# A change to a kernel

A Trainium2 kernel in raw Bass. Each change is traced through the code before it is run; then its result is given, and at the end why.

## The inputs

The reference program's inputs, by name, type and shape:

~~~text
L0_attn_a_x: float32 [2, 1024, 128]
L0_attn_a_Wq: float32 [128, 128]
L0_attn_a_bq: float32 [128]
L0_attn_a_Wk: float32 [128, 128]
L0_attn_a_bk: float32 [128]
L0_attn_a_Wv: float32 [128, 128]
L0_attn_a_bv: float32 [128]
L0_attn_a_Wo: float32 [128, 128]
L0_attn_a_bo: float32 [128]
L0_attn_b_Wq: float32 [128, 128]
L0_attn_b_bq: float32 [128]
L0_attn_b_Wk: float32 [128, 128]
L0_attn_b_bk: float32 [128]
L0_attn_b_Wv: float32 [128, 128]
L0_attn_b_bv: float32 [128]
L0_attn_b_Wo: float32 [128, 128]
L0_attn_b_bo: float32 [128]
L0_ffn_gate_w: float32 [64, 128]
L0_ffn_gate_bias: float32 [64]
L0_ffn_eg_w: float32 [64, 64, 128]
L0_ffn_eu_w: float32 [64, 64, 128]
L0_ffn_ed_w: float32 [64, 128, 64]
L0_ffn_sg_w: float32 [128, 128]
L0_ffn_su_w: float32 [128, 128]
L0_ffn_sd_w: float32 [128, 128]
~~~

## The kernel

This version passes the check below. Parts that the changes do not touch are left out, as marked.

~~~python
from contextlib import ExitStack
import concourse.bass as bass
from concourse import mybir
F32 = mybir.dt.float32
BF16 = mybir.dt.bfloat16
F16 = mybir.dt.float16
I32 = mybir.dt.int32
U32 = mybir.dt.uint32
ACT = mybir.ActivationFunctionType
ALU = mybir.AluOpType
AX = mybir.AxisListType
P = 128
B, S, C = 2, 1024, 128
NT = B * S // P
TB = S // P
H, HD = 16, 8
HG = 4
G = H // HG
NG = B * G
CH = 512
# ... lines 21 to 31 left out
SCALE = float(HD) ** -0.5
class Env:
    pass
def semaphore(nc, env, name):
# ... lines 36 to 40 left out
    env.semaphores = []
def layer_norm(nc, ctx, env, tag):
    sb = lambda n, s: ctx.enter_context(nc.sbuf_tensor(f"{tag}_{n}", s, F32))
# ... lines 44 to 49 left out
    w.step, w.var_ready, w.sd_ready, w.xn_ready, w.turned, w.copied = (semaphore(nc, env, f"{tag}_{n}") for n in (
        "step", "var_ready", "sd_ready", "xn_ready", "turned", "copied"))
    return w
def norm_vector(dve, env, w):
# ... lines 54 to 63 left out
    dve.tensor_tensor(w.r1[:, :], w.r0[:, :], w.r0[:, :], ALU.mult).then_inc(w.step, 1)
    dve.wait_ge(w.step, 2 * NT + 2)
    dve.scalar_tensor_tensor(w.r1[:, :], w.r1[:, :], -0.5, w.ve[:, :], ALU.mult, ALU.mult).then_inc(w.step, 1)
    dve.wait_ge(w.step, 2 * NT + 3)
    dve.scalar_tensor_tensor(w.rstd[:, :], w.r1[:, :], 1.5, w.r0[:, :], ALU.add, ALU.mult).then_inc(w.step, 1)
    dve.wait_ge(w.step, 2 * NT + 4)
    for t in range(NT):
        dve.tensor_scalar(w.xn[:, t, :], env.x[:, t, :], w.mv[:, t, 0:1], w.rstd[:, t:t + 1],
                          ALU.subtract, ALU.mult).then_inc(w.xn_ready, 1)
# ... lines 73 to 85 left out
def project_qkv(nc, env, tag, first):
    with ExitStack() as ctx:
        sb = lambda n, s, d: ctx.enter_context(nc.sbuf_tensor(f"{tag}_{n}", s, d))
        sem = lambda n: semaphore(nc, env, f"{tag}_{n}")
# ... lines 90 to 95 left out
        mm_done, v_done, full_ready, high_ready, rest_ready, mid_ready, low_ready, v_out = map(sem, (
            "mm_done", "v_done", "full_ready", "high_ready", "rest_ready", "mid_ready", "low_ready", "v_out"))
        constants_set = sem("constants_set")
# ... lines 99 to 102 left out
        def _(pe):
# ... lines 104 to 110 left out
            for n, (w, c) in enumerate(ORDER):
# ... lines 112 to 120 left out
        def _(act):
# ... lines 122 to 126 left out
            for n, (w, c) in enumerate(ORDER):
# ... lines 128 to 138 left out
        def _(dve):
            norm_vector(dve, env, norm)
            def low(n):
# ... lines 142 to 144 left out
                dve.tensor_tensor(part[:, w, LOW[w], cs], rest[:, n % 4, :], part[:, w, MID[w], cs], ALU.subtract).then_inc(low_ready, 1)
            for n, (w, c) in enumerate(ORDER):
                cs = slice(c * CH, (c + 1) * CH)
                dve.wait_ge(high_ready, n + 1)
                dve.tensor_tensor(rest[:, n % 4, :], full[:, n % 4, :], part[:, w, HIGH[w], cs], ALU.subtract).then_inc(rest_ready, 1)
                if n:
                    low(n - 1)
            low(len(ORDER) - 1)
# ... lines 153 to 160 left out
        def _(sp):
            for b in range(B):
                for w in range(2):
                    sp.wait_ge(low_ready, (2 * b + w + 1) * NC // B)
                    for g in range(G):
                        sp.dma_start(env.stack[w, b * G + g].rearrange("s r t -> r s t"),
                                     part[32 * g:32 * g + 32, w, :, b * S:(b + 1) * S]).then_inc(env.stored[b], 16)
                if b == 0:
                    sp.wait_ge(env.stored[0], STORES)
# ... lines 170 to 177 left out
            if first:
                pool.drain()
                for t, a, b in ZERO_ROWS[4:]:
                    pool.memset(env.stacks[t][a:b, :, :].bitcast(U32), 0).then_inc(constants_set, 1)
                pool.drain()
                for k in range(3):
                    pool.memset(env.ks[k][MAXROW:P, :, :], 1.0).then_inc(constants_set, 1)
                pool.drain()
                for k in range(3):
                    pool.memset(env.vg[k][:, :, :, :], 1.0).then_inc(constants_set, 1)
                pool.wait_ge(constants_set, 6 + len(ZERO_ROWS) - 4)
def load_group(sp, env, n, k):
    for slot, slots, *part in RUNS:
        for t, w in ((env.qs[k], 0), (env.ks[k], 1)):
            sp.dma_start(t[slot * HD:(slot + slots) * HD, :, :].rearrange("p j t -> p (j t)"),
                         env.stackn[w, n, part[w] * HD:(part[w] + slots) * HD, :]).then_inc(env.loaded[k], 16)
def attend_full(nc, env, tag):
    STEPS = 2 * TB
    FREE = 2
    FREE_SC = 3
    ONE = 1
    AHEAD = 4
    NS = 4 * STEPS
    with ExitStack() as ctx:
        sb = lambda n, s, d: ctx.enter_context(nc.sbuf_tensor(f"{tag}_{n}", s, d))
        ps = lambda n, s, d: ctx.enter_context(nc.psum_tensor(f"{tag}_{n}", s, d))
        sem = lambda n: semaphore(nc, env, f"{tag}_{n}")
        qs, ks, vg, loaded = env.qs, env.ks, env.vg, env.loaded
        prob = [sb(f"prob{i}", [P, 2, CH], F32) for i in range(4)]
        mx = [sb(f"mx{i}", [P, HG * TB, 2], F32) for i in range(3)]
        m1 = sb("m1", [P, HG * TB], F32)
        m2 = sb("m2", [P, HG * TB], F32)
        mparts = sb("mparts", [P, 3, HG * TB], BF16)
        mt = sb("mt", [3 * HG * TB, P], BF16)
        sc = [ps(f"sc{i}", [P, CH], F32) for i in range(3)]
        st = [ps(f"st{i}", [P, 2, CH], F32) for i in range(2)]
        pv = ps("pv", [P, CH], F32)
        (cleared, v_ready, sc_done, red_done, m_step, turned, m_copied, max_ready,
         st_done, exp_done, pv_done, u_out) = map(sem, (
            "cleared", "v_ready", "sc_done", "red_done", "m_step", "turned", "m_copied",
# ... lines 218 to 230 stand in the diff
        def turn_bank(k):
            return sc_bank((k + 1) % 3, TURN_TILE)[:, :].bitcast(BF16)[0:3 * HG * TB, 0:P]
        def score_blocks(s, k, nxt, nxt2):
            if s < STEPS - AHEAD:
                return [(1, (k + 1) % 3, s + AHEAD)] if nxt else []
            return [(2, (k + 2) % 3, s - (STEPS - AHEAD))] if nxt2 else []
        @block.sync
        def _(sp):
            def max_rows(n, k):
                sp.wait_ge(m_copied, n + 1)
                sp.sem_inc(env.sp_passed, 1)
                for i in range(3):
                    sp.dma_start(qs[k][MAXROW + i:MAXROW + i + 1, :, :].rearrange("p j t -> p (j t)"),
                                 mt[HG * TB * i:HG * TB * (i + 1), :]).then_inc(max_ready, 16)
            load_group(sp, env, 1, 1)
            sp.wait_ge(env.stored[1], STORES)
            for q in range(RAW_RING):
                split_load(sp, weights, q)
            max_rows(0, 0)
            def stage(r, k, nxt, nxt2):
                n = r * 3 + k
                if nxt2:
                    sp.wait_ge(st_done, ONE + n * 2 * STEPS)
                    sp.sem_inc(env.sp_passed, 1)
# ... lines 255 to 262 stand in the diff
                pool.tensor_copy(vg[k][:, :, :, 0:HD],
                                 env.vn[:, bass.ds(n, 1), :, :].rearrange("p o t (j d) -> p (o t) j d", j=HG)
                                 ).then_inc(v_ready, 1)
# ... lines 266 to 271 stand in the diff
                    pool.sem_inc(env.pool_passed, 1)
                    pool.memset(qs[(k + 2) % 3][MAXROW:MAXROW + 3, :, :].bitcast(U32), 0).then_inc(cleared, 1)
                    pool.wait_ge(cleared, n + 1)
                if nxt:
# ... lines 276 to 283 stand in the diff
                i = 4 * blk + part
                j, qt, h = i // 2 // TB, i // 2 % TB, i % 2
                pe.wait_ge(red_done, n * NS + i + 1)
                if i == TURN_TILE and not (isinstance(n, int) and n == 0):
                    pe.wait_ge(m_copied, n)
                pe.matmul(sc_bank(k, i)[:, :], qs[k][:, j, qt * P:(qt + 1) * P], ks[k][:, j, h * CH:(h + 1) * CH],
                          start=True, stop=True).then_inc(sc_done, 1)
            def transposed(n, k, s, pr):
                qh, kc = s // TB, s % TB
                pe.wait_ge(exp_done, n * 2 * STEPS + 2 * s + pr + 1)
                for h in range(2):
                    j = 2 * pr + h
                    mm = pe.matmul(st[pr][:, h, :], ks[k][:, j, kc * P:(kc + 1) * P],
                                   qs[k][:, j, qh * CH:(qh + 1) * CH], start=True, stop=True)
                mm.then_inc(st_done, 1)
            def weigh(n, k, s):
                qh, kc = s // TB, s % TB
                pe.wait_ge(exp_done, FREE + n * 2 * STEPS + 2 * s + 2)
                if kc == 0:
                    pe.wait_ge(u_out, ONE + n * 2 + qh)
                for j in range(HG):
                    mm = pe.matmul(pv[32 * j:32 * j + 32, :], vg[k][:, kc, j, :],
                                   prob[(2 * s + j // 2) % 4][:, j % 2, :], start=kc == 0, stop=kc == TB - 1)
                mm.then_inc(pv_done, 1)
            def turn_max(n, k, more):
                pe.wait_ge(m_step, 5 * n + 5)
                if more:
                    pe.wait_ge(red_done, (n + 1) * NS + TURN_TILE + 1)
                pe.transpose(turn_bank(k), mparts[:, :, :].rearrange("p a m -> p (a m)"),
                             env.ident16[:, :]).then_inc(turned, 1)
            pe.sem_inc(st_done, ONE)
            pe.sem_inc(pv_done, ONE)
            for n in range(2):
                pe.wait_ge(loaded[n], LOADS)
                for blk in range(STEPS if n == 0 else AHEAD):
                    if n == 1 and 4 * blk == TURN_TILE:
                        turn_max(0, 0, True)
                    for part in range(4):
                        score(n, n, blk, part)
            pe.wait_ge(max_ready, 48)
            transposed(0, 0, 0, 0)
            transposed(0, 0, 0, 1)
            def stage(r, k, nxt, nxt2):
                n = r * 3 + k
                pe.wait_ge(v_ready, n + 1)
                for s in range(STEPS):
                    if s == STEPS - AHEAD and nxt2:
                        pe.wait_ge(loaded[(k + 2) % 3], (r + (k + 2) // 3) * LOADS + LOADS)
                        pe.wait_ge(cleared, n + 1)
                    if s == STEPS - 1 and nxt:
                        pe.wait_ge(max_ready, 48 * n + 96)
                    blocks = score_blocks(s, k, nxt, nxt2)
                    for part in range(4):
                        for off, kk, blk in blocks:
                            score(n + off, kk, blk, part)
                        if part < 2:
                            if s < STEPS - 1:
                                transposed(n, k, s + 1, part)
                            elif nxt:
                                transposed(n + 1, (k + 1) % 3, 0, part)
                        if part == 2:
# ... lines 345 to 351 stand in the diff
            def copy_max(n, k):
                act.wait_ge(turned, n + 1)
                if not (isinstance(n, int) and n == 0):
                    act.wait_ge(max_ready, n * 48)
                act.copy(mt[:, :], turn_bank(k)).then_inc(m_copied, 1)
            def exponential(n, s, pr):
                e = 2 * s + pr
                act.wait_ge(st_done, ONE + n * 2 * STEPS + e + 1)
                act.activation(prob[e % 4][:, :, :].rearrange("p a c -> p (a c)"),
                               st[pr][:, :, :].rearrange("p a c -> p (a c)"), ACT.Exp,
                               scale=SCALE).then_inc(exp_done, 1)
            def sums_out(n, half):
                act.wait_ge(pv_done, ONE + n * STEPS + TB * (half + 1))
                act.copy(env.u[:, bass.ds(n, 1), half * CH:(half + 1) * CH].rearrange("p o c -> p (o c)"),
                         pv[:, :]).then_inc(u_out, 1)
            act.sem_inc(u_out, ONE)
            copy_max(0, 0)
            for pr in range(2):
                exponential(0, 0, pr)
            def stage(r, k, nxt, nxt2):
                n = r * 3 + k
                for s in range(STEPS):
                    act.wait_ge(pv_done, ONE + n * STEPS + s)
                    if s == TB:
                        sums_out(n, 0)
                    for pr in range(2):
                        if s < STEPS - 1:
                            exponential(n, s + 1, pr)
                        elif nxt:
                            exponential(n + 1, 0, pr)
                        if s == STEPS - 1 and pr == 1:
# ... lines 383 to 389 stand in the diff
            def reduce_block(n, k, blk):
                for i in range(4 * blk, 4 * blk + 4):
                    dve.wait_ge(sc_done, n * NS + i + 1)
                    dve.tensor_reduce(mx[k][:, i // 2, i % 2:i % 2 + 1], sc_bank(k, i)[:, :], AX.X, ALU.max).then_inc(red_done, 1)
            def cut_max(n, k):
                dve.wait_ge(red_done, FREE_SC + (n + 1) * NS)
                dve.tensor_reduce(m1[:, :], mx[k][:, :, :], AX.X, ALU.max, negate=True).then_inc(m_step, 1)
                if not (isinstance(n, int) and n == 0):
                    dve.wait_ge(turned, n)
                dve.wait_ge(m_step, 5 * n + 1)
                dve.tensor_copy(mparts[:, 0, :], m1[:, :]).then_inc(m_step, 1)
                dve.wait_ge(m_step, 5 * n + 2)
                dve.tensor_tensor(m2[:, :], m1[:, :], mparts[:, 0, :], ALU.subtract).then_inc(m_step, 1)
                dve.wait_ge(m_step, 5 * n + 3)
                dve.tensor_copy(mparts[:, 1, :], m2[:, :]).then_inc(m_step, 1)
                dve.wait_ge(m_step, 5 * n + 4)
                dve.tensor_tensor(mparts[:, 2, :], m2[:, :], mparts[:, 1, :], ALU.subtract).then_inc(m_step, 1)
            for blk in range(STEPS):
                reduce_block(0, 0, blk)
            cut_max(0, 0)
            for blk in range(AHEAD):
# ... lines 411 to 423 stand in the diff
    ONE = 1
    AHEAD = 4
    TURN = 0
    W2 = 2 * BAND
    with ExitStack() as ctx:
        sb = lambda n, s, d: ctx.enter_context(nc.sbuf_tensor(f"{tag}_{n}", s, d))
        ps = lambda n, s, d: ctx.enter_context(nc.psum_tensor(f"{tag}_{n}", s, d))
        sem = lambda n: semaphore(nc, env, f"{tag}_{n}")
        qs, ks, vg, loaded = env.qs, env.ks, env.vg, env.loaded
        prob = [sb(f"prob{i}", [P, W2], F32) for i in range(4)]
        m1 = [sb(f"m1{i}", [P, HG, TB], F32) for i in range(3)]
        m2 = sb("m2", [P, HG * TB], F32)
        mparts = sb("mparts", [P, 3, HG * TB], BF16)
        mt = sb("mt", [3 * HG * TB, P], BF16)
        sc = [ps(f"sc{i}", [P, W2], F32) for i in range(2)]
        st = [ps(f"st{i}", [P, W2], F32) for i in range(3)]
        pv = [ps(f"pv{i}", [P, CH], F32) for i in range(2)]
        turn = ps("turn", [P, 2 * CH], BF16)
        (cleared, v_ready, sc_done, red_done, m_step, turned, m_copied, max_ready,
         st_done, exp_done, pv_done, u_out) = map(sem, (
            "cleared", "v_ready", "sc_done", "red_done", "m_step", "turned", "m_copied",
            "max_ready", "st_done", "exp_done", "pv_done", "u_out"))
        block = ctx.enter_context(nc.Block())
        mask_q, mask_q0, mask_k = env.masks
        LOOPED = 6
        def stages(eng, stage):
            with eng.Fori(0, LOOPED // 3) as i:
                for k in range(3):
                    stage(i, k, True, True)
            stage(LOOPED // 3, 0, True, False)
            stage(LOOPED // 3, 1, False, False)
        def score_blocks(s, k, nxt, nxt2):
            if s < STEPS - AHEAD:
                return [(1, (k + 1) % 3, s + AHEAD)] if nxt else []
            return [(2, (k + 2) % 3, s - (STEPS - AHEAD))] if nxt2 else []
        @block.sync
        def _(sp):
            def max_rows(n, k):
                sp.wait_ge(m_copied, n + 1)
# ... lines 463 to 468 left out
            sp.wait_ge(env.stored[1], STORES)
            def stage(r, k, nxt, nxt2):
                n = r * 3 + k
                if nxt2:
                    sp.wait_ge(st_done, ONE + n * 2 * STEPS)
                    sp.sem_inc(env.sp_passed, 1)
                    load_group(sp, env, n + 2, (k + 2) % 3)
                if nxt:
                    max_rows(n + 1, (k + 1) % 3)
            stages(sp, stage)
        @block.gpsimd
        def _(pool):
            def copy_v(n, k):
                pool.tensor_copy(vg[k][:, :, :, 0:HD],
                                 env.vn[:, bass.ds(n, 1), :, :].rearrange("p o t (j d) -> p (o t) j d", j=HG)
                                 ).then_inc(v_ready, 1)
            copy_v(0, 0)
            def stage(r, k, nxt, nxt2):
                n = r * 3 + k
                if nxt2:
                    pool.wait_ge(st_done, ONE + n * 2 * STEPS)
                    pool.wait_ge(v_ready, n + 1)
                    pool.sem_inc(env.pool_passed, 1)
                    pool.memset(qs[(k + 2) % 3][MAXROW:MAXROW + 3, :, :].bitcast(U32), 0).then_inc(cleared, 1)
                    pool.wait_ge(cleared, n + 1)
                if nxt:
                    pool.wait_ge(pv_done, ONE + n * STEPS)
                    pool.sem_inc(env.pool_passed, 1)
                    copy_v(n + 1, (k + 1) % 3)
            stages(pool, stage)
        @block.tensor
        def _(pe):
# ... lines 501 to 537 left out
            def stage(r, k, nxt, nxt2):
                n = r * 3 + k
                pe.wait_ge(max_ready, 48 * n + 48)
                pe.wait_ge(v_ready, n + 1)
                for s in range(STEPS):
                    width = BAND if s < STEPS - 1 else P
                    if s == STEPS - AHEAD and nxt2:
                        pe.wait_ge(loaded[(k + 2) % 3], (r + (k + 2) // 3) * LOADS + LOADS)
                        pe.wait_ge(cleared, n + 1)
                    for pr in range(2):
                        e = 2 * s + pr
                        bank = st[(k + e) % 3]
                        pe.wait_ge(exp_done, n * 2 * STEPS + e + 1)
                        pe.matmul(bank[:, :], env.ident16[:, :], mask_k[:, :], start=True, stop=True)
                        for h in range(2):
                            j = 2 * pr + h
                            mm = pe.matmul(bank[:, h * BAND:h * BAND + width], ks[k][:, j, s * P:(s + 1) * P],
                                           qs[k][:, j, s * P:s * P + width], start=False, stop=True,
                                           skip_group_check=True)
                        mm.then_inc(st_done, 1)
                    for off, kk, qt in score_blocks(s, k, nxt, nxt2):
                        scores(n + off, kk, qt)
                    if s:
                        weigh(n, k, s - 1)
                    if s == STEPS - AHEAD + TURN and nxt:
                        turn_max(n + 1)
                weigh(n, k, STEPS - 1)
            stages(pe, stage)
        @block.scalar
        def _(act):
# ... lines 568 to 575 left out
            def stage(r, k, nxt, nxt2):
                n = r * 3 + k
                for s in range(STEPS):
                    if s >= 2:
                        act.wait_ge(pv_done, ONE + n * STEPS + s - 1)
                    for pr in range(2):
                        e = 2 * s + pr
                        act.wait_ge(st_done, ONE + n * 2 * STEPS + e + 1)
                        act.activation(prob[e % 4][:, :], st[(k + e) % 3][:, :], ACT.Exp,
                                       scale=SCALE).then_inc(exp_done, 1)
                    if s in (TB // 2, STEPS - 1):
                        half = 0 if s == TB // 2 else 1
                        act.wait_ge(pv_done, ONE + n * STEPS + TB // 2 * (half + 1))
                        act.copy(env.u[:, bass.ds(n, 1), half * CH:(half + 1) * CH].rearrange("p o c -> p (o c)"),
                                 pv[half][:, :]).then_inc(u_out, 1)
                    if s == STEPS - AHEAD + TURN and nxt:
                        copy_max(n + 1)
            stages(act, stage)
        @block.vector
        def _(dve):
            dve.sem_inc(red_done, FREE_SC)
            def reduce_tile(n, k, qt):
                for pr in range(2):
                    dve.wait_ge(sc_done, n * 2 * STEPS + 2 * qt + pr + 1)
                    dve.tensor_reduce(m1[k][:, 2 * pr:2 * pr + 2, qt], sc[pr][:, :].rearrange("p (h r) -> p h r", h=2),
                                      AX.X, ALU.max, negate=True).then_inc(red_done, 1)
            def cut_max(n, k):
# ... lines 603 to 608 left out
                dve.tensor_tensor(m2[:, :], m, mparts[:, 0, :], ALU.subtract).then_inc(m_step, 1)
# ... lines 610 to 612 left out
                dve.tensor_tensor(mparts[:, 2, :], m2[:, :], mparts[:, 1, :], ALU.subtract).then_inc(m_step, 1)
# ... lines 614 to 618 left out
            def stage(r, k, nxt, nxt2):
                n = r * 3 + k
                for s in range(STEPS):
                    for off, kk, qt in score_blocks(s, k, nxt, nxt2):
                        reduce_tile(n + off, kk, qt)
                        if qt == STEPS - 1:
                            cut_max(n + off, kk)
            stages(dve, stage)
def project_out(nc, env, tag):
    with ExitStack() as ctx:
        sb = lambda n, s, d: ctx.enter_context(nc.sbuf_tensor(f"{tag}_{n}", s, d))
        ps = lambda n, s, d: ctx.enter_context(nc.psum_tensor(f"{tag}_{n}", s, d))
        sem = lambda n: semaphore(nc, env, f"{tag}_{n}")
# ... lines 632 to 638 left out
        ut_done, rden_ready, att_ready, at_done, attT_ready, out_done, xb_ready, x_ready = map(sem, (
# ... lines 640 to 677 left out
        def _(dve):
# ... lines 679 to 682 left out
            def divide(t):
# ... lines 684 to 689 left out
                dve.tensor_tensor(att[:, t % 2, :].rearrange("p (h i) -> p h i", h=H), heads[:, :, 0:HD],
                                  rden[:, t, :].rearrange("p (h i) -> p h i", i=1).to_broadcast([P, H, HD]),
                                  ALU.mult).then_inc(att_ready, 1)
# ... lines 693 to 702 left out
def set_up(nc, env, d):
    with ExitStack() as ctx:
        sem = lambda n: semaphore(nc, env, f"setup_{n}")
        loaded, made, rows_set = map(sem, ("loaded", "made", "rows_set"))
# ... lines 707 to 745 left out
            mq, mq0, mk = env.masks
            for m in (mq, mq0):
                keep(m, -1, 1, -1)
            keep(mk, 0, 1, -1)
            pool.wait_ge(made, 10)
            for m in (mq, mq0):
                keep(m, WIN, -1, 1)
            keep(mk, WIN - 1, -1, 1)
            pool.wait_ge(made, 13)
            keep(mq0, -WIN, 1, 0)
            pool.wait_ge(made, 14)
            for m in (env.fresh, env.fresh_groups):
                pool.memset(m[:, :, :], 1.0).then_inc(made, 1)
            pool.wait_ge(made, 16)
            for m in (env.fresh, env.fresh_groups):
                pool.memset(m[:, :, 0:1], 0.0).then_inc(made, 1)
            pool.wait_ge(made, 18)
def attention(nc, env, a, tag, attend, first=False):
    env.wqk, env.bqk, env.wv, env.bv, env.wo, env.bo = a.wqk, a.bqk, a.wv, a.bv, a.wo, a.bo
    with ExitStack() as ctx:
        sb = lambda n, s, d: ctx.enter_context(nc.sbuf_tensor(f"{tag}_{n}", s, d))
        env.u = sb("u", [P, NG, S], F32)
        env.loaded = [semaphore(nc, env, f"{tag}_loaded{i}") for i in range(3)]
        env.stored = [semaphore(nc, env, f"{tag}_stored{b}") for b in range(B)]
        env.q_cleared = semaphore(nc, env, f"{tag}_q_cleared")
        env.vn = sb("vn", [P, NG, TB, HG * HD], F32)
        with ExitStack() as c2:
            env.xnT = c2.enter_context(nc.sbuf_tensor(f"{tag}_xnT", [P, B * S], F32))
            project_qkv(nc, env, tag + "qkv", first)
        attend(nc, env, tag + "att")
        project_out(nc, env, tag + "out")
    end_of_layer(nc, env)
E, GROUPS, TOPG, TOPK = 64, 8, 4, 6
SHARED = 2
PAIRS = (E + SHARED) // 2
ROWS = SHARED + E
EXP_BITS = 0x7F800000
HALF_TOP = 2.0 ** 14
PIECE = 11
PIECES = [(i, j) for i in range(3) for j in range(0, PAIRS, PIECE)]
# ... lines 786 to 846 stand in the diff
    dve.tensor_scalar(w.pow2[:, :].bitcast(I32), w.pow2[:, :].bitcast(I32), EXP_BITS, None,
                      ALU.bitwise_and).then_inc(w.step, 1)
    dve.wait_ge(w.step, 2)
    dve.tensor_scalar(w.pow2[:, :], w.pow2[:, :], 2.0 ** -60, 1.0 / HALF_TOP, ALU.max, ALU.mult).then_inc(w.step, 1)
    dve.wait_ge(w.step, 3)
    dve.reciprocal(w.scale[:, :], w.pow2[:, :]).then_inc(w.step, 1)
    dve.tensor_copy(env.unscale[:, 0:3], w.pow2[:, :]).then_inc(w.step, 1)
    dve.wait_ge(w.step, 5)
    dve.tensor_tensor(env.unscale[:, 3:4], w.scale[:, 0:1], w.scale[:, 1:2], ALU.mult).then_inc(w.step, 1)
    dve.wait_ge(w.step, 6)
    dve.tensor_scalar(env.unscale[:, 3:4], env.unscale[:, 3:4], 2.0 ** -29, None, ALU.mult).then_inc(w.step, 1)
    dve.tensor_scalar(env.unscale[:, 4:5], env.unscale[:, 0:1], env.unscale[:, 1:2], 2.0 ** 29,
# ... lines 859 to 876 stand in the diff
        sb = lambda n, s, t: ctx.enter_context(nc.sbuf_tensor(f"{tag}_{n}", s, t))
        ps = lambda n, s, t: ctx.enter_context(nc.psum_tensor(f"{tag}_{n}", s, t))
        sem = lambda n: semaphore(nc, env, f"{tag}_{n}")
        sc, masked, weighted = (sb(n, [P, NT, E], F32) for n in ("sc", "masked", "weighted"))
        gs = sb("gs", [P, NT, GROUPS], F32)
        gsel = sb("gsel", [P, NT, GROUPS], F32)
        total = sb("total", [P, NT], F32)
        inv = sb("inv", [P, NT], F32)
        lg = [ps(f"lg{i}", [P, 4, E], F32) for i in range(NC)]
        lg_done, sig_ready, step, masked_ready, inv_ready, weighted_ready = map(sem, (
            "lg_done", "sig_ready", "step", "masked_ready", "inv_ready", "weighted_ready"))
        xh_ready, xl_ready = map(sem, ("xh_ready", "xl_ready"))
        def picker(name, n):
            w = Env()
            w.top8 = sb(name + "_top8", [P, NT, 8], F32)
            w.above = sb(name + "_above", [P, NT, 8], F32)
            w.quota = sb(name + "_quota", [P, NT], F32)
            w.gt, w.eq, w.rank, w.keep = (sb(f"{name}_{m}", [P, NT, n], BF16) for m in ("gt", "eq", "rank", "keep"))
            return w
        of_groups, of_experts = picker("groups", GROUPS), picker("experts", E)
        norm = layer_norm(nc, ctx, env, tag + "ln")
        block = ctx.enter_context(nc.Block())
        @block.tensor
        def _(pe):
            norm_tensor(pe, env, norm)
            for c in range(NC):
                pe.wait_ge(norm.copied, c + 1)
                for t in range(4):
                    tile = (4 * c + t) * P
                    mm = pe.matmul(lg[c][:, t, :], env.xnT[:, tile:tile + P], env.gate[:, :], start=True, stop=True)
                mm.then_inc(lg_done, 1)
        @block.scalar
        def _(act):
            norm_scalar(act, env, norm)
            for c in range(NC):
                act.wait_ge(lg_done, c + 1)
                act.activation(sc[:, 4 * c:4 * c + 4, :], lg[c][:, :, :], ACT.Sigmoid).then_inc(sig_ready, 1)
            for c in range(NC):
                cs = slice(c * CH, (c + 1) * CH)
                act.copy(env.xh[:, cs], env.xnT[:, cs]).then_inc(xh_ready, 1)
        @block.gpsimd
        def _(pool):
            for c in range(NC):
                cs = slice(c * CH, (c + 1) * CH)
                pool.wait_ge(xh_ready, c + 1)
                pool.tensor_tensor(env.xl[:, cs], env.xnT[:, cs], env.xh[:, cs], ALU.subtract).then_inc(xl_ready, 1)
            pool.wait_ge(xl_ready, NC)
            pool.wait_ge(inv_ready, 1)
            pool.tensor_tensor(weighted[:, :, :], masked[:, :, :],
                               inv[:, :].rearrange("p (t o) -> p t o", o=1).to_broadcast([P, NT, E]),
                               ALU.mult).then_inc(weighted_ready, 1)
# ... lines 928 to 932 left out
        def _(dve):
# ... lines 934 to 937 left out
            def done(ins):
# ... lines 939 to 944 left out
            def pick(w, values, n, k, fresh):
# ... lines 946 to 949 left out
                done(dve.tensor_tensor(w.eq[:, :, :], values[:, :, :], wide(kth, n), ALU.is_equal))
                goes_on(dve.tensor_reduce(w.quota[:, :], w.above[:, :, 0:k], AX.X, ALU.add))
                flat = lambda a: a[:, :, :].rearrange("p t e -> p (t e)")
                done(dve.tensor_tensor_scan(flat(w.rank), flat(fresh), flat(w.eq), 0.0, ALU.mult, ALU.add))
                done(dve.tensor_scalar(w.quota[:, :], w.quota[:, :], -1.0, float(k), ALU.mult, ALU.add))
                done(dve.tensor_tensor(w.keep[:, :, :], w.rank[:, :, :], wide(w.quota[:, :], n), ALU.is_le))
                done(dve.tensor_tensor(w.keep[:, :, :], w.keep[:, :, :], w.eq[:, :, :], ALU.mult))
                done(dve.tensor_tensor(w.keep[:, :, :], w.keep[:, :, :], w.gt[:, :, :], ALU.add))
# ... lines 958 to 964 left out
            done(dve.tensor_reduce(gs[:, :, :], sc[:, :, :].rearrange("p t (g e) -> p t g e", g=GROUPS), AX.X, ALU.max))
# ... lines 966 to 968 left out
            done(dve.tensor_copy(gsel[:, :, :], of_groups.keep[:, :, :]))
            dve.tensor_tensor(square(masked), square(sc), gsel[:, :, :].rearrange(
                "p t (g o) -> p t g o", o=1).to_broadcast([P, NT, GROUPS, GROUPS]), ALU.mult).then_inc(masked_ready, 1)
            dve.wait_ge(masked_ready, 1)
            best(of_experts, masked)
            done(dve.tensor_reduce(total[:, :], of_experts.top8[:, :, 0:TOPK], AX.X, ALU.add))
            done(dve.tensor_scalar(total[:, :], total[:, :], 1e-8, None, ALU.add))
            done(dve.reciprocal(inv[:, :], total[:, :]))
            dve.tensor_scalar(inv[:, :], inv[:, :], env.unscale[:, 3:4], None, ALU.mult).then_inc(inv_ready, 1)
# ... lines 978 to 981 left out
            done(dve.tensor_tensor(env.comb[:, :, SHARED:ROWS], of_experts.keep[:, :, :], weighted[:, :, :], ALU.mult))
def load_matrices(sp, env, j, k):
    sp.dma_start(env.wt[k][:, :, :].rearrange("p a c -> p (a c)"), env.wsplit[j, :, :]).then_inc(env.wt_in[k], 16)
def experts(nc, env, tag, out):
# ... lines 986 to 990 left out
    with ExitStack() as ctx:
        sb = lambda n, s, t: ctx.enter_context(nc.sbuf_tensor(f"{tag}_{n}", s, t))
        ps = lambda n, s, t: ctx.enter_context(nc.psum_tensor(f"{tag}_{n}", s, t))
        sem = lambda n: semaphore(nc, env, f"{tag}_{n}")
# ... lines 995 to 1000 left out
        high = [sb(f"high{i}", [P, CH], F16) for i in range(3)]
        low = [sb(f"low{i}", [P, CH], F16) for i in range(3)]
# ... lines 1003 to 1006 left out
        cb_in = [sem(f"cb_in{i}") for i in range(3)]
        g_done, u_done, sil_ready, up_ready, hid_ready, high_ready, low_ready, down_done = map(sem, (
            "g_done", "u_done", "sil_ready", "up_ready", "hid_ready", "high_ready", "low_ready", "down_done"))
        sum_ready, back_done, x_ready, comb_turned, comb_copied, comb_stored, cb_filled = map(sem, (
            "sum_ready", "back_done", "x_ready", "comb_turned", "comb_copied", "comb_stored", "cb_filled"))
        out_done = sem("out_done")
        block = ctx.enter_context(nc.Block())
        def looped(eng, body):
            with eng.Fori(0, ROUNDS - 1) as r:
# ... lines 1016 to 1020 left out
        def _(sp):
            def weights(j, k):
# ... lines 1023 to 1030 left out
            for k in range(1, 3):
                weights(k, k)
            with sp.Fori(0, ROUNDS - 1) as r:
                for k in range(3):
# ... lines 1035 to 1037 left out
                    weights(r * 3 + k + 3, k)
# ... lines 1039 to 1045 left out
        def _(pe):
            def gate_up(q, i, r):
# ... lines 1048 to 1052 left out
                for bank, a, done in ((gate, 0, g_done), (up, 2, u_done)):
# ... lines 1054 to 1056 left out
                    pe.matmul(o, wt[k][:, a + 1, :], env.xh[:, cs], start=False, stop=True).then_inc(done, 1)
            def down(q, i, first, last):
# ... lines 1059 to 1062 left out
                pe.matmul(o, wt[k][:, 4, :], high[i % 3][:, :], start=first, stop=False, **skip)
                pe.matmul(o, wt[k][:, 5, :], high[i % 3][:, :], start=False, stop=False, **skip)
                pe.wait_ge(low_ready, FREE3 + q + 1)
                pe.matmul(o, wt[k][:, 4, :], low[i % 3][:, :], start=False, stop=last, **skip).then_inc(down_done, 1)
# ... lines 1067 to 1079 left out
            with pe.Fori(1, ROUNDS - 1) as r:
# ... lines 1081 to 1096 left out
        def _(act):
            def silu(q, i):
                act.wait_ge(g_done, q + 1)
                act.activation(sil[i % 2][:, :], gate[i % 2][:, :], ACT.Silu, scale=env.unscale[:, 0:1]).then_inc(sil_ready, 1)
            def high_part(q, i):
                act.wait_ge(down_done, q + 1)
                act.wait_ge(hid_ready, ONE + q + 1)
                act.copy(high[i % 3][:, :], hid[i % 3][:, :]).then_inc(high_ready, 1)
# ... lines 1105 to 1117 left out
            for c in range(NC):
                act.wait_ge(down_done, FREE3 + QN - NC + c + 1)
                act.activation(sums[c][:, :], acc[c][:, :], ACT.Identity,
                               scale=env.unscale[:, 4:5]).then_inc(sum_ready, 1)
        @block.vector
        def _(dve):
# ... lines 1124 to 1126 left out
            def times_up(q, i):
                dve.wait_ge(sil_ready, q + 1)
                dve.wait_ge(u_done, q + 1)
                dve.scalar_tensor_tensor(act_up[i % 3][:, :], up[i % 2][:, :], env.unscale[:, 1:2], sil[i % 2][:, :],
                                         ALU.mult, ALU.mult).then_inc(up_ready, 1)
            def times_weight(q, i, r):
# ... lines 1133 to 1137 left out
                dve.tensor_tensor(hid[i % 3][:, :], act_up[i % 3][:, :], cb[k][:, c * CH:(c + 1) * CH],
                                  ALU.mult).then_inc(hid_ready, 1)
# ... lines 1140 to 1155 left out
        def _(pool):
            pool.sem_inc(low_ready, FREE3)
            def body(q, i, r, last):
                pool.wait_ge(high_ready, q + 1)
                pool.wait_ge(down_done, q + 1)
                pool.tensor_tensor(low[i % 3][:, :], hid[i % 3][:, :], high[i % 3][:, :], ALU.subtract).then_inc(low_ready, 1)
            looped(pool, body)
def moe(nc, env, tag, out=None):
    with ExitStack() as ctx:
        env.xh = ctx.enter_context(nc.sbuf_tensor(f"{tag}_xh", [P, B * S], F16))
        env.xl = ctx.enter_context(nc.sbuf_tensor(f"{tag}_xl", [P, B * S], F16))
        env.comb = ctx.enter_context(nc.sbuf_tensor(f"{tag}_comb", [P, NT, ROWS], F32))
        env.wt = [ctx.enter_context(nc.sbuf_tensor(f"{tag}_wt{i}", [P, 6, P], F16)) for i in range(3)]
        env.wt_in = [semaphore(nc, env, f"{tag}_wt_in{i}") for i in range(3)]
# ... lines 1170 to 1174 left out
def transformer(nc, d, out):
    env = Env()
    with ExitStack() as ctx:
        sb = lambda n, s, t: ctx.enter_context(nc.sbuf_tensor(n, s, t))
        env.semaphores = []
        env.x = sb("x_res", [P, NT, C], F32)
        env.ident = sb("ident", [P, P], F32)
        env.ident16 = sb("ident16", [P, P], BF16)
        env.masks = [sb(f"mask{i}", [P, 2 * BAND], BF16) for i in range(3)]
        env.gate = sb("gate_w", [P, E], F32)
        env.gate_bias = sb("gate_b", [P, E], F32)
        env.fresh = sb("fresh", [P, NT, E], BF16)
        env.fresh_groups = sb("fresh_g", [P, NT, GROUPS], BF16)
        env.unscale = sb("unscale", [P, 5], F32)
        env.a, env.b = Env(), Env()
# ... lines 1190 to 1197 left out
        env.sp_passed, env.pool_passed = (ctx.enter_context(nc.semaphore(n)) for n in ("sp_passed", "pool_passed"))
        env.qs = [sb(f"qs{i}", [P, HG, S], BF16) for i in range(3)]
        env.ks = [sb(f"ks{i}", [P, HG, S], BF16) for i in range(3)]
        env.stacks = env.qs + env.ks
        env.sources = d
        env.vg = [sb(f"vg{i}", [P, TB, HG, VW], F32) for i in range(3)]
        env.stack = nc.dram_tensor("stack", [2, NG, 3, HD * HG, S], BF16).ap()
        env.stackn = env.stack.rearrange("w n s (d j) t -> w n (s d) (j t)", d=HD)
        env.wsplit = nc.dram_tensor("wsplit", [PAIRS, P, 6 * P], F16).ap()
        env.comb_rows = nc.dram_tensor("comb", [ROWS, B * S], F32).ap()
        env.comb2 = env.comb_rows.rearrange("(j e) t -> j e t", e=2)
# ... lines 1209 to 1246 left out
~~~

## The check

Each version is built for the chip and then run in the instruction-level simulator with its race detector on. The run must end, and the outputs must be finite and agree with the reference within bounds. A version can fail by a data race, a semaphore race, a deadlock, NaN or inf, wrong values, a read of memory that it has not written, or a refusal by the build. The simulator fills memory that was never written with NaN and refuses most reads of bytes that still belong to an earlier tile. The race detector takes semaphore waits and drains, with what follows from them, as order. Queue order serves between TensorE's matmuls and transposes, except in the row-tile case below; on another engine it does not order a compute instruction's write after an earlier compute instruction's read, whatever the distance. It also counts as data races, when nothing orders them, two engines on one PSUM bank and 32-partition quadrant, reads included; two matmuls from different row tiles of one tiling mode into one bank and quadrant; and two Pool instructions in which different Q7 cores both read or both write the same 16 partitions, the cores being counted from each operand's start partition. A wait on an engine's compute instruction covers its earlier compute instructions. Most reads of SBUF or PSUM bytes last written under another tensor's name are refused, padding included.

## Change 1, to the kernel above

~~~diff
--- before.py
+++ after.py
@@ -218,13 +218,9 @@
             "max_ready", "st_done", "exp_done", "pv_done", "u_out"))
         weights = splitter(nc, ctx, env, env.sources)
         block = ctx.enter_context(nc.Block())
-        LOOPED = 6
-        def stages(eng, stage):
-            with eng.Fori(0, LOOPED // 3) as i:
-                for k in range(3):
-                    stage(i, k, True, True)
-            stage(LOOPED // 3, 0, True, False)
-            stage(LOOPED // 3, 1, False, False)
+        def stages(stage):
+            for n in range(NG):
+                stage(n // 3, n % 3, n + 1 < NG, n + 2 < NG)
         def sc_bank(k, i):
             return sc[(NS * k + i) % 3]
         TURN_TILE = 4 * 1
@@ -255,8 +251,10 @@
                     load_group(sp, env, n + 2, (k + 2) % 3)
                 if nxt:
                     max_rows(n + 1, (k + 1) % 3)
-            stages(sp, stage)
-            split_sync(sp, env, weights)
+                split_sync(sp, env, weights, n)
+            stages(stage)
+            for i in range(CUT_RING):
+                sp.wait_ge(weights.stored[i], 16 * len(range(i, len(PIECES), CUT_RING)))
         @block.gpsimd
         def _(pool):
             def copy_v(n, k):
@@ -266,6 +264,7 @@
             copy_v(0, 0)
             def stage(r, k, nxt, nxt2):
                 n = r * 3 + k
+                split_gpsimd(pool, weights, n)
                 if nxt2:
                     pool.wait_ge(st_done, ONE + n * 2 * STEPS)
                     pool.wait_ge(v_ready, n + 1)
@@ -276,8 +275,7 @@
                     pool.wait_ge(pv_done, ONE + n * STEPS)
                     pool.sem_inc(env.pool_passed, 1)
                     copy_v(n + 1, (k + 1) % 3)
-            stages(pool, stage)
-            split_gpsimd(pool, weights)
+            stages(stage)
         @block.tensor
         def _(pe):
             def score(n, k, blk, part):
@@ -345,7 +343,7 @@
                             weigh(n, k, s)
                     if s == STEPS - AHEAD + TURN_TILE // 4 - 1 and nxt:
                         turn_max(n + 1, (k + 1) % 3, nxt2)
-            stages(pe, stage)
+            stages(stage)
         @block.scalar
         def _(act):
             act.sem_inc(exp_done, FREE)
@@ -383,7 +381,7 @@
                             sums_out(n, 1)
                     if s == STEPS - AHEAD + TURN_TILE // 4 - 1 and nxt:
                         copy_max(n + 1, (k + 1) % 3)
-            stages(act, stage)
+            stages(stage)
         @block.vector
         def _(dve):
             dve.sem_inc(red_done, FREE_SC)
@@ -411,13 +409,14 @@
                 reduce_block(1, 1, blk)
             def stage(r, k, nxt, nxt2):
                 n = r * 3 + k
+                if n == SCALE_STAGE:
+                    split_scales(dve, env, weights)
                 for s in range(STEPS):
                     for off, kk, blk in score_blocks(s, k, nxt, nxt2):
                         reduce_block(n + off, kk, blk)
                         if blk == STEPS - 1:
                             cut_max(n + off, kk)
-            stages(dve, stage)
-            split_vector(dve, env, weights)
+            stages(stage)
 def attend_banded(nc, env, tag):
     STEPS = TB
     FREE_ST, FREE_SC = 3, 2
@@ -786,61 +785,76 @@
 RAW_RING, CUT_RING = 5, 5
 RESIDENT = len(PIECES) - RAW_RING
 LOADED = 2 * len(PIECES) - RAW_RING
-POOL_CUTS = (2, 5, 8)
+TOP_STAGES = {0: range(RAW_RING), 1: range(RAW_RING, len(PIECES))}
+FOLDS = (32, 16, 8, 4, 2, 1)
+SCALE_STAGE = 2
+CUT_STAGES = {3: range(CUT_RING), 4: range(CUT_RING, len(PIECES))}
 def splitter(nc, ctx, env, d):
     sb = lambda n, s, t: ctx.enter_context(nc.sbuf_tensor(f"split_{n}", s, t))
     sem = lambda n: semaphore(nc, env, f"split_{n}")
     w = Env()
     w.raw = [sb(f"raw{i}", [P, PIECE, P], F32) for i in range(RAW_RING)]
     w.cut = [sb(f"cut{i}", [P, PIECE, 2, P], F16) for i in range(CUT_RING)]
-    w.top = sb("top", [P, len(PIECES)], F32)
-    w.alltop = sb("alltop", [P, len(PIECES)], F32)
+    w.tops = sb("tops", [P, 3, PIECE, P // 2], F32)
+    w.top = sb("top", [P, 3 * PIECE], F32)
+    w.alltop = sb("alltop", [P, 3 * PIECE], F32)
     w.pow2 = sb("pow2", [P, 3], F32)
     w.scale = sb("scale", [P, 3], F32)
     w.raw_in = [sem(f"raw_in{i}") for i in range(RAW_RING)]
     w.stored = [sem(f"stored{i}") for i in range(CUT_RING)]
-    w.topped, w.reduced, w.step, w.high, w.pool_high, w.low = map(sem, (
-        "topped", "reduced", "step", "high", "pool_high", "low"))
+    w.begun, w.topped, w.folded, w.reduced, w.step, w.high, w.low = map(sem, ("begun", "topped", "folded", "reduced", "step", "high", "low"))
     w.sources = [d[n].rearrange("p (j c) -> p j c", c=P) for n in ("wg", "wu", "wd")]
     return w
 def split_load(sp, w, q):
     i, j = PIECES[q % len(PIECES)]
     sp.dma_start(w.raw[q % RAW_RING][:, :, :], w.sources[i][:, j:j + PIECE, :]).then_inc(w.raw_in[q % RAW_RING], 16)
-def split_sync(sp, env, w):
+def split_sync(sp, env, w, n):
     N = len(PIECES)
-    for q in range(RAW_RING, N):
-        sp.wait_ge(w.topped, q - RAW_RING + 1)
-        split_load(sp, w, q)
-    for t in range(N):
-        sp.wait_ge(w.low, t + 1)
-        if N + t < LOADED:
-            split_load(sp, w, N + t)
-        i, j = PIECES[(RESIDENT + t) % N]
-        sp.dma_start(env.wsplit[j:j + PIECE, :, 2 * i * P:2 * (i + 1) * P].rearrange("j p n -> p j n"),
-                     w.cut[t % CUT_RING][:, :, :, :].rearrange("p j a c -> p j (a c)")).then_inc(w.stored[t % CUT_RING], 16)
-    for i in range(CUT_RING):
-        sp.wait_ge(w.stored[i], 16 * len(range(i, N, CUT_RING)))
-def cut_high(eng, w, t, done):
-    q = RESIDENT + t
-    i = PIECES[q % len(PIECES)][0]
-    eng.wait_ge(w.raw_in[q % RAW_RING], 16 * (q // RAW_RING + 1))
-    if t >= CUT_RING:
-        eng.wait_ge(w.stored[t % CUT_RING], 16 * (t // CUT_RING))
-    eng.tensor_scalar(w.cut[t % CUT_RING][:, :, 0, :], w.raw[q % RAW_RING][:, :, :], w.scale[:, i:i + 1], None,
-                      ALU.mult).then_inc(done, 1)
-def split_gpsimd(pool, w):
+    if n == 0:
+        for q in range(RAW_RING, N):
+            sp.wait_ge(w.topped, q - RAW_RING + 1)
+            split_load(sp, w, q)
+    if n in CUT_STAGES:
+        for t in CUT_STAGES[n]:
+            sp.wait_ge(w.low, t + 1)
+            if N + t < LOADED:
+                split_load(sp, w, N + t)
+            i, j = PIECES[(RESIDENT + t) % N]
+            sp.dma_start(env.wsplit[j:j + PIECE, :, 2 * i * P:2 * (i + 1) * P].rearrange("j p n -> p j n"),
+                         w.cut[t % CUT_RING][:, :, :, :].rearrange("p j a c -> p j (a c)")).then_inc(w.stored[t % CUT_RING], 16)
+def split_gpsimd(pool, w, n):
     N = len(PIECES)
-    pool.wait_ge(w.topped, N)
-    pool.partition_all_reduce(w.alltop[:, :], w.top[:, :], P, bass.bass_isa.ReduceOp.max).then_inc(w.reduced, 1)
-    pool.wait_ge(w.step, 4)
-    for t in POOL_CUTS:
-        cut_high(pool, w, t, w.pool_high)
-def split_vector(dve, env, w):
-    N = len(PIECES)
-    for q in range(N):
-        dve.wait_ge(w.raw_in[q % RAW_RING], 16 * (q // RAW_RING + 1))
-        dve.tensor_reduce(w.top[:, q:q + 1], w.raw[q % RAW_RING][:, :, :].rearrange("p j c -> p (j c)"), AX.X, ALU.max,
-                          apply_absolute_value=True).then_inc(w.topped, 1)
+    if n in TOP_STAGES:
+        for q in TOP_STAGES[n]:
+            i, j = PIECES[q]
+            top, raw = w.tops[:, i, :, :], w.raw[q % RAW_RING]
+            pool.wait_ge(w.raw_in[q % RAW_RING], 16 * (q // RAW_RING + 1))
+            if j:
+                pool.wait_ge(w.topped, q)
+                pool.tensor_tensor(top, raw[:, :, 0:P // 2], top, ALU.abs_max).then_inc(w.begun, 1)
+                pool.wait_ge(w.begun, q - i)
+            pool.tensor_tensor(top, raw[:, :, P // 2:P], top if j else raw[:, :, 0:P // 2], ALU.abs_max).then_inc(w.topped, 1)
+    if n == SCALE_STAGE - 1:
+        pool.wait_ge(w.topped, N)
+        for f, half in enumerate(FOLDS):
+            out = w.tops[:, :, :, 0:half] if half > 1 else w.top[:, :].rearrange("p (i j c) -> p i j c", i=3, c=1)
+            pool.tensor_tensor(out, w.tops[:, :, :, 0:half], w.tops[:, :, :, half:2 * half], ALU.max).then_inc(w.folded, 1)
+            pool.wait_ge(w.folded, f + 1)
+        pool.partition_all_reduce(w.alltop[:, :], w.top[:, :], P, bass.bass_isa.ReduceOp.max).then_inc(w.reduced, 1)
+    if n in CUT_STAGES:
+        pool.wait_ge(w.step, 4)
+        for t in CUT_STAGES[n]:
+            q = RESIDENT + t
+            i = PIECES[q % N][0]
+            pool.wait_ge(w.raw_in[q % RAW_RING], 16 * (q // RAW_RING + 1))
+            if t >= CUT_RING:
+                pool.wait_ge(w.stored[t % CUT_RING], 16 * (t // CUT_RING))
+            pool.tensor_scalar(w.cut[t % CUT_RING][:, :, 0, :], w.raw[q % RAW_RING][:, :, :], w.scale[:, i:i + 1], None,
+                               ALU.mult).then_inc(w.high, 1)
+            pool.wait_ge(w.high, t + 1)
+            pool.scalar_tensor_tensor(w.cut[t % CUT_RING][:, :, 1, :], w.raw[q % RAW_RING][:, :, :], w.scale[:, i:i + 1],
+                                      w.cut[t % CUT_RING][:, :, 0, :], ALU.mult, ALU.subtract).then_inc(w.low, 1)
+def split_scales(dve, env, w):
     dve.wait_ge(w.reduced, 1)
     dve.tensor_reduce(w.pow2[:, :], w.alltop[:, :].rearrange("p (i j) -> p i j", i=3), AX.X, ALU.max).then_inc(w.step, 1)
     dve.wait_ge(w.step, 1)
@@ -859,18 +873,6 @@
                       ALU.mult, ALU.mult).then_inc(w.step, 1)
     dve.wait_ge(w.step, 8)
     dve.tensor_tensor(env.unscale[:, 4:5], env.unscale[:, 4:5], env.unscale[:, 2:3], ALU.mult).then_inc(w.step, 1)
-    own = 0
-    for t in range(N):
-        if t in POOL_CUTS:
-            dve.wait_ge(w.pool_high, POOL_CUTS.index(t) + 1)
-        else:
-            cut_high(dve, w, t, w.high)
-            own += 1
-            dve.wait_ge(w.high, own)
-        q = RESIDENT + t
-        i = PIECES[q % N][0]
-        dve.scalar_tensor_tensor(w.cut[t % CUT_RING][:, :, 1, :], w.raw[q % RAW_RING][:, :, :], w.scale[:, i:i + 1],
-                                 w.cut[t % CUT_RING][:, :, 0, :], ALU.mult, ALU.subtract).then_inc(w.low, 1)
     dve.wait_ge(w.step, 9)
 def route(nc, env, tag):
     with ExitStack() as ctx:
~~~

### Trace

1. The diff in order.
   - `stages` loses its `Fori` and becomes a Python loop over n = 0..7.
   - Sync calls `split_sync(..., n)` at the end of each stage, then waits on `stored`.
   - Pool calls `split_gpsimd(pool, weights, n)` at the start of each stage.
   - Tensor and Scalar change only the call form.
   - Vector runs `split_scales` when n == 2.
   - Constants: `TOP_STAGES`, `FOLDS`, `CUT_STAGES` appear and `POOL_CUTS` goes.
   - Buffers: `tops` is new; `top` and `alltop` widen to 33 columns.
   - Semaphores: `begun` and `folded` are added, `pool_high` removed.
   - Maxima, folds and both cuts move to Pool; Vector's cutting loop goes.

2. Unrolling. NG = 2 × 4 = 8. The old code ran n = 0..5 with both flags true, n = 6 with (True, False) and n = 7 with (False, False). The new flags `n + 1 < NG, n + 2 < NG` give the same. Does an integer n switch any guard on `n == 0`? Inside stages, `score`, `copy_max` and `cut_max` receive n+1 or n+2, at least 1, so their waits remain. `r` and `k` match the old numbering.

3. Piece counts. PAIRS = 33 and PIECE = 11 give nine pieces, RESIDENT = 4, LOADED = 13. The prologue loads q = 0..4 before `max_rows(0, 0)`. Stage 0 on Sync loads q = 5..8 after `topped` 1..4. For q = 6 the wait is `topped >= 2`, the second instruction of q = 1. A wait on it covers the earlier `begun` instruction, which also reads `raw[1]`. No read is overwritten.

4. `begun` counts. q = 0 has j = 0 and does one operation. q = 1 and 2 wait for 1 and 2 (q - 0). q = 4 and 5 wait for 3 and 4 (q - 1). q = 7 and 8 wait for 5 and 6 (q - 2). Increments are 1..6 in that order, so each count matches. Before the first operation of a j > 0 piece, `wait_ge(w.topped, q)` covers the previous writer of `top`; between the two operations `begun` covers it. The j = 0 pieces write all 11 × 64 elements of their slice from loaded bytes, so no unwritten `tops` is read.

5. Folding. In stage 1 Pool waits `topped >= 9`. Half = 32 reads columns 0..31 and 32..63 and writes 0..31, exactly over its first input. Each of six operations is followed by `folded >= f + 1`. The last, half = 1, writes all 33 elements of `top`. Every operand starts at partition 0, so the cores keep their partitions. `partition_all_reduce` follows `folded >= 6`, which closes its reads across partitions. `alltop` is split as i = 3, j = 11, the order in which `top` was written, so each matrix gets its own maximum. All values are nonnegative after `abs_max`, so plain `max` in the folds keeps the result.

6. Does stage 0/1 form a cycle? Pool stage 0 needs raw q = 0..4, already issued by Sync. It then clears the rows (`cleared` = 1) and copies v (`v_ready` = 2). Sync stage 0 waits `m_copied >= 2` in `max_rows(1, 1)`, which Scalar gives in stage 0 at s = 12. Tensor needs `cleared >= 1` and `loaded[2]` there, both earlier. Sync then loads q = 5..8, and Pool stage 1 proceeds. Tensor needs `cleared >= 2` only at s = 12 of stage 1 and `v_ready >= 3` only in stage 2. Sync's work for these does not wait on Tensor's later stages. The chain is acyclic.

7. Scale. Vector stage 2 begins with `wait_ge(w.reduced, 1)`, met by Pool stage 1, which needs nothing from Vector stage 2. Steps 1..9 keep their waits, the last being `wait_ge(w.step, 9)`. Pool waits `step >= 4`: after step 3 `reciprocal` is issued before the copy into `unscale`, so the fourth increment is the one that publishes `scale`. Vector is strict FIFO by the Trainium skill's TensorE page.

8. Cuts, stage 3. t = 0..4 use q = 4..8 in raw slots 4,0,1,2,3. The waits are 16, then 32 four times, and the loads have given those. `high` reaches t + 1 before the `scalar_tensor_tensor` reads plane 0. `low` then increments. Sync stage 3, after `m_copied >= 5`, waits low 1..5, reloads q = 9..12 into slots 4,0,1,2 for t = 0..3, and stores each cut.

9. Cuts, stage 4. t = 5..8 use q = 9..12, waiting raw_in[4] >= 32 and raw_in[0..2] >= 48. Slot 0 has loads q = 0, 5, 10, making 48. `stored[t % 5] >= 16` is met by stage 3 stores. Can Pool stage 4 block Sync stage 3? Sync stage 3 depends on Tensor reaching s = 12 of stage 3, which needs `cleared >= 4` from Pool stage 3. That came after Pool's cuts, which need only raw and `step`. Tensor stage 4 needs `v_ready >= 5`, from Pool stage 3 too. At s = 12 it needs `cleared >= 5`, which Pool gives after its stage 4 cuts. Sync stage 4 then passes `m_copied >= 6` and sees low 6..9. No cycle.

10. Overwriting. `cut[0]` plane 0 at t = 5 overwrites data read by Pool at t = 0 and by the store DMA. `stored[0] >= 16` follows that DMA, which followed `low >= 1`, so both reads are ordered. A raw reload waits for `low`, which covers the high cut. The DMA page asks for full counts of 16 and one semaphore per in-flight slot; no two stores or loads on one semaphore are in flight together. Final `stored` waits are 32 for i = 0..3 and 16 for i = 4: matching t = 0..8.

11. Legality. All Pool operands are SBUF. `tensor_scalar` with a pointer scalar already ran on Pool. New there are `abs_max` and `max` in `tensor_tensor`, and `scalar_tensor_tensor`. The Trainium skill does not say whether Pool accepts each; this stays a build risk. Patterns have at most three free dims.

12. Space. `tops` takes 3 × 11 × 64 × 4 = 8448 bytes and the wider maxima 192, so growth is 8640 bytes per partition. Printed tensors (raw and cut 56320, qs and ks 49152, u 32768, prob 16384, vn and x 8192 each) leave room, but VW, BAND and the projection weights are not printed, so a total cannot be formed. One more semaphore is net added.

13. The forecast is a pass. The riskiest new access is Pool's rewrite of a `cut` slot in stage 4, closed by `pool.wait_ge(w.stored[t % CUT_RING], 16 * (t // CUT_RING))`. The remaining doubt is a refusal by the build, over a Pool operation or over space.

Verdict before the run: it passes the check (chance of passing: 77 in 100).

### Result

The version was refused by the build.

~~~text
AssertionError: tensor_tensor on nc.gpsimd: abs_max with in0 dt.float32, in1 dt.float32 and out dt.float32 has no Pool-engine datapath: with a floating-point out the Pool engine runs only pow, or add, subtract and mult on floating-point inputs (neuron-cc: NCC_IBIR766 "the Pool engine only supports pow/add/subtract/mult for float TensorTensor", or NCC_IXCG966 / NCC_IXCG083 when in0 is a 32- or 64-bit integer); use nc.vector.tensor_tensor
  line 278, in _: stages(stage)
  line 223, in stages: stage(n // 3, n % 3, n + 1 < NG, n + 2 < NG)
  line 267, in stage: split_gpsimd(pool, weights, n)
  line 836, in split_gpsimd: pool.tensor_tensor(top, raw[:, :, P // 2:P], top if j else raw[:, :, 0:P // 2], ALU.abs_max).then_inc(w.topped, 1)
~~~

## Trying a fix

The build refuses the first `ALU.abs_max` that `split_gpsimd` issues (the line that increments `topped`): inputs and output are dt.float32, and Pool's float `tensor_tensor` runs only pow, add, subtract and mult. The change set this off by moving the maxima to Pool. Its other `abs_max` line and the `ALU.max` in the `FOLDS` loop have the same slip. The maxima need another engine. Vector's `tensor_reduce` with `apply_absolute_value` passed before; run by `TOP_STAGES`, it keeps them inside the stages and gives one column per piece, so folds, `tops`, `begun` and `folded` go. Step 11 also doubted Pool's `scalar_tensor_tensor`, which the message does not judge. That line likely fails next, so Pool scales `raw` in place and subtracts with `tensor_tensor`, the form `experts` runs on Pool.

~~~diff
--- before.py
+++ after.py
@@ -410,4 +410,5 @@
             def stage(r, k, nxt, nxt2):
                 n = r * 3 + k
+                split_tops(dve, weights, n)
                 if n == SCALE_STAGE:
                     split_scales(dve, env, weights)
@@ -787,5 +788,4 @@
 LOADED = 2 * len(PIECES) - RAW_RING
 TOP_STAGES = {0: range(RAW_RING), 1: range(RAW_RING, len(PIECES))}
-FOLDS = (32, 16, 8, 4, 2, 1)
 SCALE_STAGE = 2
 CUT_STAGES = {3: range(CUT_RING), 4: range(CUT_RING, len(PIECES))}
@@ -796,12 +796,11 @@
     w.raw = [sb(f"raw{i}", [P, PIECE, P], F32) for i in range(RAW_RING)]
     w.cut = [sb(f"cut{i}", [P, PIECE, 2, P], F16) for i in range(CUT_RING)]
-    w.tops = sb("tops", [P, 3, PIECE, P // 2], F32)
-    w.top = sb("top", [P, 3 * PIECE], F32)
-    w.alltop = sb("alltop", [P, 3 * PIECE], F32)
+    w.top = sb("top", [P, len(PIECES)], F32)
+    w.alltop = sb("alltop", [P, len(PIECES)], F32)
     w.pow2 = sb("pow2", [P, 3], F32)
     w.scale = sb("scale", [P, 3], F32)
     w.raw_in = [sem(f"raw_in{i}") for i in range(RAW_RING)]
     w.stored = [sem(f"stored{i}") for i in range(CUT_RING)]
-    w.begun, w.topped, w.folded, w.reduced, w.step, w.high, w.low = map(sem, ("begun", "topped", "folded", "reduced", "step", "high", "low"))
+    w.topped, w.reduced, w.step, w.high, w.low = map(sem, ("topped", "reduced", "step", "high", "low"))
     w.sources = [d[n].rearrange("p (j c) -> p j c", c=P) for n in ("wg", "wu", "wd")]
     return w
@@ -823,22 +822,14 @@
             sp.dma_start(env.wsplit[j:j + PIECE, :, 2 * i * P:2 * (i + 1) * P].rearrange("j p n -> p j n"),
                          w.cut[t % CUT_RING][:, :, :, :].rearrange("p j a c -> p j (a c)")).then_inc(w.stored[t % CUT_RING], 16)
+def split_tops(dve, w, n):
+    if n in TOP_STAGES:
+        for q in TOP_STAGES[n]:
+            dve.wait_ge(w.raw_in[q % RAW_RING], 16 * (q // RAW_RING + 1))
+            dve.tensor_reduce(w.top[:, q:q + 1], w.raw[q % RAW_RING][:, :, :].rearrange("p j c -> p (j c)"), AX.X, ALU.max,
+                              apply_absolute_value=True).then_inc(w.topped, 1)
 def split_gpsimd(pool, w, n):
     N = len(PIECES)
-    if n in TOP_STAGES:
-        for q in TOP_STAGES[n]:
-            i, j = PIECES[q]
-            top, raw = w.tops[:, i, :, :], w.raw[q % RAW_RING]
-            pool.wait_ge(w.raw_in[q % RAW_RING], 16 * (q // RAW_RING + 1))
-            if j:
-                pool.wait_ge(w.topped, q)
-                pool.tensor_tensor(top, raw[:, :, 0:P // 2], top, ALU.abs_max).then_inc(w.begun, 1)
-                pool.wait_ge(w.begun, q - i)
-            pool.tensor_tensor(top, raw[:, :, P // 2:P], top if j else raw[:, :, 0:P // 2], ALU.abs_max).then_inc(w.topped, 1)
     if n == SCALE_STAGE - 1:
         pool.wait_ge(w.topped, N)
-        for f, half in enumerate(FOLDS):
-            out = w.tops[:, :, :, 0:half] if half > 1 else w.top[:, :].rearrange("p (i j c) -> p i j c", i=3, c=1)
-            pool.tensor_tensor(out, w.tops[:, :, :, 0:half], w.tops[:, :, :, half:2 * half], ALU.max).then_inc(w.folded, 1)
-            pool.wait_ge(w.folded, f + 1)
         pool.partition_all_reduce(w.alltop[:, :], w.top[:, :], P, bass.bass_isa.ReduceOp.max).then_inc(w.reduced, 1)
     if n in CUT_STAGES:
@@ -852,7 +843,10 @@
             pool.tensor_scalar(w.cut[t % CUT_RING][:, :, 0, :], w.raw[q % RAW_RING][:, :, :], w.scale[:, i:i + 1], None,
                                ALU.mult).then_inc(w.high, 1)
-            pool.wait_ge(w.high, t + 1)
-            pool.scalar_tensor_tensor(w.cut[t % CUT_RING][:, :, 1, :], w.raw[q % RAW_RING][:, :, :], w.scale[:, i:i + 1],
-                                      w.cut[t % CUT_RING][:, :, 0, :], ALU.mult, ALU.subtract).then_inc(w.low, 1)
+            pool.wait_ge(w.high, 2 * t + 1)
+            pool.tensor_scalar(w.raw[q % RAW_RING][:, :, :], w.raw[q % RAW_RING][:, :, :], w.scale[:, i:i + 1], None,
+                               ALU.mult).then_inc(w.high, 1)
+            pool.wait_ge(w.high, 2 * t + 2)
+            pool.tensor_tensor(w.cut[t % CUT_RING][:, :, 1, :], w.raw[q % RAW_RING][:, :, :],
+                               w.cut[t % CUT_RING][:, :, 0, :], ALU.subtract).then_inc(w.low, 1)
 def split_scales(dve, env, w):
     dve.wait_ge(w.reduced, 1)
~~~

No float maximum is left in a Pool `tensor_tensor`. Vector's stage 0 needs only the prologue's five loads, and its stage 1 needs Sync's stage 0 loads, which wait on nothing later than Vector's stage 0. `top` and `alltop` return to nine columns and `tops` goes. In-place scaling comes after `high` reaches 2t + 1, the subtraction after 2t + 2, and a reload after `low`. Each `raw` load is cut once. The remaining doubt is a hidden fault in the unrolled schedule or program. Chance of passing: 80 in 100.

The patched version failed with a data race.

~~~text
RaceCondition: Serialization hazard (Pool instruction with Q7 core 4 writing SBUF partitions 64-79 then Pool instruction with Q7 core 0 writing SBUF partitions 64-79): the earlier instruction is Pool instruction #42 and engine Pool is only synchronized with Pool instructions through #40 when the current instruction issues; two Q7 cores both reading, or both writing, the same 16 SBUF partitions at the same time can corrupt data and hang the Pool engine (seen on trn2 hardware). Make the Pool engine wait for the earlier instruction's completion before it issues the current one.
Earlier instruction:
I-595 :  PL PartitionAllReduce wait:S[split_topped]>=9 out=[dt.float32@split_alltop_set:[[9, 128], [1, 9]]] in=[dt.float32@split_top_set:[[9, 128], [1, 9]]] isa_opcode=240 verify=True op_name=PartitionAllReduce _channels=128 _reduce_op=ReduceOp.max  update:S[split_reduced]++1
Current instruction:
[cut]
~~~

### A second try, on top of the first

The first fault is gone: the build passes, and a race that the refusal hid now shows. In #42, `PartitionAllReduce`, core 4 of Pool writes partitions 64-79 of `alltop`, because the operand starts at partition 0. A later Pool instruction writes the same partitions with core 0, so its operand starts at 64. Its text is cut; it is likely stage 1's `memset` of the `MAXROW` rows. Before that memset Pool waits for `st_done` and `v_ready`, neither of which covers the reduction, and the message has Pool synchronized only through #40. The change set this off by moving `split_gpsimd` ahead of the memset. The last `tensor_tensor` of stages 3 and 4 stands before the same memset equally uncovered. A repair makes Pool wait for `reduced`, and for the last `low`, where those instructions are issued.

~~~diff
--- before.py
+++ after.py
@@ -833,4 +833,5 @@
         pool.wait_ge(w.topped, N)
         pool.partition_all_reduce(w.alltop[:, :], w.top[:, :], P, bass.bass_isa.ReduceOp.max).then_inc(w.reduced, 1)
+        pool.wait_ge(w.reduced, 1)
     if n in CUT_STAGES:
         pool.wait_ge(w.step, 4)
@@ -849,4 +850,5 @@
             pool.tensor_tensor(w.cut[t % CUT_RING][:, :, 1, :], w.raw[q % RAW_RING][:, :, :],
                                w.cut[t % CUT_RING][:, :, 0, :], ALU.subtract).then_inc(w.low, 1)
+        pool.wait_ge(w.low, CUT_STAGES[n].stop)
 def split_scales(dve, env, w):
     dve.wait_ge(w.reduced, 1)
~~~

Pool now waits for `reduced` at 1 after the reduction, and for `low` at 5 in stage 3 and 9 in stage 4, the counts its own cuts give. Each wait covers every earlier Pool instruction, so no core still works when the memset starts. `v_ready` and `cleared` already close the remaining changes of start partition. Both waits are for Pool's own increments, so no cycle is added. A fault in a later, not yet simulated stage is the remaining risk. Chance of passing: 84 in 100.

The patched version passed the check.

With both patches the check finds no fault, so the waits on `reduced` and `low` leave no race that it reports; the version was not run on a chip. The message's current instruction is cut, so it is an inference that this is the `memset`, and that the `memset` starts at partition 64 rests on left-out lines. The maxima leave Pool for Vector. No run tested the `low` wait or the replacement of `scalar_tensor_tensor` alone. "Each `raw` load is cut once" is false: the cuts use q = 4..12, so loads 0..3 serve only the maxima.

## Why change 1 failed

The deciding rule comes from the first message: with a floating-point output, Pool `tensor_tensor` runs only `pow`, or `add`, `subtract` and `mult` on floating-point inputs. Before the change the absolute maximum was Vector's `tensor_reduce`, so the rule was not touched. Whether Pool's `scalar_tensor_tensor` would be refused was not run.

The refusal hid a second fault. Pool's Q7 cores are counted from the operand's start partition, so two consecutive Pool instructions with different starts can put two cores on the same 16 partitions. Queue order does not separate them. As the Trainium skill's "GPSIMD Engine Reference" states, consecutive Pool instructions are no barrier between cores; a wait on the earlier one's completion is. Before the change `partition_all_reduce` and Pool's cuts came after all the stages, so no row-clearing `memset` of this block followed them.

On a chip. The build refuses this version, so no program exists and nothing reaches a chip.

The trace in hindsight. Step 11 went wrong. It named the right place, "New there are `abs_max` and `max` in `tensor_tensor`", and then left it as a build risk, while step 13 still forecast a pass. The printed code pointed the other way: the earlier version kept the absolute maximum on Vector, and the Pool `tensor_tensor` calls printed elsewhere use only `ALU.subtract` and `ALU.mult`. That is a warning, not proof; the operator rule itself had to be known.

Step 5 argued that `max` keeps the result without asking whether Pool could run it. It also checked start partitions only inside the folds and the reduction: "Every operand starts at partition 0, so the cores keep their partitions." The next Pool instruction in stage 1 is the `memset` at `MAXROW`, and no wait on the reduction stands between. Steps 8 to 10 likewise did not ask what follows the last cut of stages 3 and 4.

The counts hold on recount: `begun` 1 to 6, the `raw_in` waits of 16, 32 and 48, the final `stored` waits, and 8640 bytes of growth. The step 11 doubt about `scalar_tensor_tensor` is not settled by the runs, since the patched version no longer has that instruction on Pool.

To carry over. When elementwise work moves to Pool, check each instruction's operator together with its input and output dtypes: a floating-point `tensor_tensor` there takes `pow`, `add`, `subtract` or `mult`, and not `abs_max`. An operator that no other Pool `tensor_tensor` in the kernel uses should weigh against a pass. Then compare the start partitions of the moved instructions with those of their new Pool neighbours, and look for a completion wait or an explicit drain wherever the difference lets different cores both read, or both write, the same 16 partitions.
